# A change to a kernel

A Trainium2 kernel in raw Bass. Each change is traced through the code before it is run; then its result is given, and at the end why.

## The inputs

From the reference program:

~~~python
kernel_name = 'mk_xattn_ffn_d4_seqx_r4_e61f0c'
~~~

The reference program's inputs, by name, type and shape:

~~~text
x: float32 [8, 112, 256]
ctx_512: float32 [8, 375, 128]
L0_xattn_Wq: float32 [256, 256]
L0_xattn_bq: float32 [256]
L0_xattn_Wk: float32 [128, 256]
L0_xattn_bk: float32 [256]
L0_xattn_Wv: float32 [128, 256]
L0_xattn_bv: float32 [256]
L0_xattn_Wo: float32 [256, 256]
L0_xattn_bo: float32 [256]
L0_ffn_Wg: float32 [8, 256, 256]
L0_ffn_Wu: float32 [8, 256, 256]
L0_ffn_Wd: float32 [8, 256, 256]
L0_ffn_Wr: float32 [256, 8]
L0_ffn_temperature: float32 [1]
L1_xattn_ln1_g: float32 [256]
L1_xattn_ln1_b: float32 [256]
L1_xattn_ln2_g: float32 [256]
L1_xattn_ln2_b: float32 [256]
L1_xattn_a1_wq: float32 [16, 256, 32]
L1_xattn_a1_wk: float32 [16, 256, 32]
L1_xattn_a1_wv: float32 [16, 256, 32]
L1_xattn_a1_li1_w: float32 [512, 256]
L1_xattn_a1_li1_b: float32 [256]
L1_xattn_a1_lnx_g: float32 [256]
L1_xattn_a1_lnx_b: float32 [256]
L1_xattn_a1_lny_g: float32 [256]
L1_xattn_a1_lny_b: float32 [256]
L1_xattn_a1_ln3_g: float32 [256]
L1_xattn_a1_ln3_b: float32 [256]
L1_xattn_a1_li2_w: float32 [256, 1024]
L1_xattn_a1_li2_b: float32 [1024]
L1_xattn_a1_li3_w: float32 [1024, 256]
L1_xattn_a1_li3_b: float32 [256]
L1_xattn_a2_wq: float32 [16, 256, 32]
L1_xattn_a2_wk: float32 [16, 128, 32]
L1_xattn_a2_wv: float32 [16, 128, 32]
L1_xattn_a2_li1_w: float32 [512, 256]
L1_xattn_a2_li1_b: float32 [256]
L1_xattn_a2_lnx_g: float32 [256]
L1_xattn_a2_lnx_b: float32 [256]
L1_xattn_a2_lny_g: float32 [128]
L1_xattn_a2_lny_b: float32 [128]
L1_xattn_a2_ln3_g: float32 [256]
L1_xattn_a2_ln3_b: float32 [256]
L1_xattn_a2_li2_w: float32 [256, 1024]
L1_xattn_a2_li2_b: float32 [1024]
L1_xattn_a2_li3_w: float32 [1024, 256]
L1_xattn_a2_li3_b: float32 [256]
L1_ffn_router_w: float32 [64, 256]
L1_ffn_w_gate: float32 [64, 256, 192]
L1_ffn_w_up: float32 [64, 256, 192]
L1_ffn_w_down: float32 [64, 192, 256]
L1_ffn_ws_gate_up: float32 [256, 384]
L1_ffn_ws_down: float32 [192, 256]
L2_xattn_Wq: float32 [256, 256]
L2_xattn_Wkv: float32 [512, 128]
L2_xattn_Wo: float32 [256, 256]
L2_ffn_centroids: float32 [16, 256]
L2_ffn_expert_biases: float32 [16]
L2_ffn_Wr: float32 [16, 256, 256]
L2_ffn_br: float32 [16, 256]
L2_ffn_Ws: float32 [2, 256, 256]
L2_ffn_bs: float32 [2, 256]
L3_xattn_Wq: float32 [256, 256]
L3_xattn_bq: float32 [256]
L3_xattn_Wk: float32 [128, 256]
L3_xattn_bk: float32 [256]
L3_xattn_Wv: float32 [128, 256]
L3_xattn_bv: float32 [256]
L3_ffn_w_gate: int32 [768, 256]
L3_ffn_w_up: int32 [768, 256]
L3_ffn_w_down: int32 [256, 768]
~~~

## The kernel

This version passes the check below. Parts that the changes do not touch are left out, as marked.

~~~python
from contextlib import ExitStack
import concourse.bass as bass
from concourse import mybir
ALU = mybir.AluOpType
ACT = mybir.ActivationFunctionType
F32 = mybir.dt.float32
I32 = mybir.dt.int32
U32 = mybir.dt.uint32
AX_X = mybir.AxisListType.X
NB, TQ, DM = 8, 112, 256
TK, DC, KP = 375, 128, 125
KJ = TK // KP
NT = NB * TQ
NH = 16
# ... lines 15 to 35 left out
WA, WA_N = layout([("q0", 512), ("k0", 256), ("v0", 256), ("o0", 512), ("r0", 16)]
# ... lines 37 to 43 left out
WI_N = 3 * 1536
RING_N = 1280
RA, RA_N = layout([(n, DM) for n in ("bv0", "bo0", "ln1g", "ln1b", "ln2g", "ln2b", "o1b", "g1b", "o2b", "g2b")])
RC, RC_N = layout([(n, DM) for n in ("bs0", "bs1", "bv4")] + [("ebias", DM)])
CO, CO_N = layout([("bq0", 2), ("bk0", 2), ("x1g", 2), ("x1b", 2), ("y1g", 2), ("y1b", 2), ("n1g", 2), ("n1b", 2),
# ... lines 49 to 57 left out
    def by(self, ins):
        self.sent += 1
        ins.then_inc(self.sem, self.step)
    def wait(self, eng, n=1):
        self.skip(eng, n)
        eng.wait_ge(self.sem, self.seen[eng.engine] * self.step)
# ... lines 64 to 67 left out
def build(nc, T):
    x_d = T["x"].rearrange("b t d -> (b t) d")
    ctx_d = T["ctx"].rearrange("b (j p) d -> b p j d", p=KP)
    out_d = T["out"].rearrange("b t d -> (b t) d")
    with ExitStack() as ctx:
# ... lines 73 to 90 left out
        def w(name, a=None, table=WA):
            at, n = table[name]
            v = W[:, at:at + n]
            return v if a is None else v.rearrange("p (a b) -> p a b", a=a)
        def wc(name, a=None):
            return w(name, a, WC)
        def row(name, p=TQ, table=RA, base=WA_N):
            at, n = table[name]
            return W[0:p, base + at:base + at + n]
        INT0 = WC_N
        FLT0 = INT0 + WI_N
        RC0 = FLT0 + WI_N
        RING0 = RC0 + RC_N
# ... lines 104 to 120 left out
        def col(name, c=0, p=128):
            at = CO[name][0] + c
            return cols[0:p, at:at + 1]
# ... lines 124 to 128 left out
        slots = []
        loop_sems = []
        for s in range(2):
            S = Slot()
            S.s = s
            slots.append(S)
# ... lines 135 to 137 left out
            S.ctx_sums, S.ctxT_ready, S.z_ready, S.xn_ready = [
                signal(n) for n in ("ctx_sums", "ctxT_ready", "z_ready", "xn_ready")]
            S.xnT_sums, S.xnT_ready, S.proj_v_sums, S.proj_v_done = [
                signal(n) for n in ("xnT_sums", "xnT_ready", "proj_v_sums", "proj_v_done")]
            S.proj_s_sums, S.proj_s_done, S.score_sums, S.nmax_ready = [
                signal(n) for n in ("proj_s_sums", "proj_s_done", "score_sums", "nmax_ready")]
# ... lines 144 to 162 left out
            S.A, S.B, S.O, S.T = [banks[4 * s + n] for n in range(4)]
# ... lines 164 to 168 left out
            S.ctx = S.oc[0:KP, 0:KJ * DC].rearrange("p (j d) -> p j d", j=KJ)
            S.o = S.oc[0:TQ, :]
            S.yT = f("yT", [128, TK])
            S.kv = f("kv", [128, 4 * TK + KJ * 512])
            S.K = S.kv[:, 0:4 * TK].rearrange("p (c k) -> p c k", c=4)
            S.V = S.kv[:, 4 * TK:].rearrange("p (j n) -> p j n", j=KJ)
# ... lines 175 to 179 left out
            S.Q = f("Q", [128, 4, 4, TQ])
            S.P = f("P", [128, 2, TK])
            S.z = S.P[0:KP, :, :].rearrange("p a b -> p (a b)")[:, 0:KJ * DC].rearrange("p (j d) -> p j d", j=KJ)
            pt = f("PT", [128, 2 * KJ * TQ])
            S.PT = pt[:].rearrange("p (a j t) -> p a j t", a=2, j=KJ)
            S.ctxT = pt[:, 0:TK]
            S.Q1 = pt[:, TK:TK + 2 * TQ].rearrange("p (c t) -> p c t", c=2)
            S.oT = S.kv[:, 4 * TK + KJ * 512 - 4 * TQ:].rearrange("p (c t) -> p c t", c=4)
            S.st, S.mv, S.hv = f("st", [128, 6]), f("mv", [128, KJ, 2]), f("hv", [128, KJ])
            S.rstd, S.nt = f("rstd", [128, KJ]), f("nt", [128, KJ])
            S.nmax, S.rs, S.rinv = f("nmax", [TQ, NH]), f("rs", [TQ, NH]), f("rinv", [TQ, NH])
# ... lines 191 to 200 left out
        def scalar_turns(keys):
            return lambda h: keys == TK and h % 3 == 2
# ... lines 203 to 210 left out
        go = {e.engine: sem(f"go{n}") for n, e in enumerate((nc.sync, nc.tensor, nc.vector, nc.scalar))}
        const_in, vconst = sem("const_in"), sem("vconst")
        first_in, spare_in, notes = sem("first_in"), sem("spare_in"), sem("notes")
        w_in = {n: sem(f"w_in_{n}") for n in ("attn0", "ffn0", "attn1", "attn2", "route1")}
        wc_in, wi_in, w3_ready = sem("wc_in"), sem("wi_in"), sem("w3_ready")
        for S in slots:
# ... lines 217 to 236 left out
        def run_pair(program, *args):
            programs = [program(S, *args) for S in slots]
            kinds = [[] for S in slots]
            while not kinds[0] or kinds[0][-1] is not None:
                todo = [S.s for S in slots]
# ... lines 242 to 248 left out
            assert same == kinds, [(n, a, b) for n, (a, b) in enumerate(zip(same[0], kinds[0])) if a != b][:3]
        block = ctx.enter_context(nc.Block())
        @block.sync
        def _(sp):
# ... lines 253 to 260 left out
            for S in slots:
# ... lines 262 to 267 left out
            with sp.Fori(0, NB // 2) as i:
                for S in slots:
                    sp.wait_ge(S.scattered, i * 16 * TOP1 + 16)
                    S.tok_in.by(sp.dma_start(S.tok[:], T["tokens"][bass.ds(i * 2 * TQ + S.s * TQ, TQ), :]))
                for S in slots:
                    refill(S, x_d, i, 3)
                for S in slots:
                    S.slots_ready.wait(sp)
                    S.stored.by(sp.dma_start(xn1_d[bass.ds(i * 2 * TQ + S.s * TQ, TQ), :], S.xn[:]))
                for S in slots:
                    S.x_ready.wait(sp)
                    S.stored.by(sp.dma_start(xmid_d[bass.ds(i * 2 * TQ + S.s * TQ, TQ), :], S.x[:]))
                for S in slots:
# ... lines 281 to 297 left out
            sp.dma_start(W[:, 0:WC_N], T["wc"]).then_inc(wc_in, 16)
            sp.dma_start(W[:, RC0:RC0 + RC_N], T["rc"].partition_broadcast(128)).then_inc(wc_in, 16)
            for S in slots:
# ... lines 301 to 309 left out
            with sp.Fori(0, NB // 2) as i:
                for S in slots:
                    refill(S, xmid_d, i, 1)
                for S in slots:
                    S.x_ready.wait(sp)
                    S.stored.by(sp.dma_start(out_d[bass.ds(i * 2 * TQ + S.s * TQ, TQ), :], S.x[:]))
                for S in slots:
# ... lines 317 to 320 left out
        def _(pool):
            def release():
# ... lines 323 to 325 left out
                for g in go.values():
                    pool.sem_inc(g, 1)
            zero = slots[0].P[:, 0, 0:NSLOT // 128].bitcast(U32)
# ... lines 329 to 331 left out
            for S in slots:
                half = slice(S.s * NSLOT // 2, (S.s + 1) * NSLOT // 2)
                pool.dma_start(token_d[half].rearrange("(p c) o -> p (c o)", p=128), zero[:, 0:NSLOT // 256]).then_inc(S.scattered, 16)
            for S in slots:
                pool.wait_ge(S.scattered, 16)
            pool.memset(taken[:], 0.0).then_inc(vconst, 1)
            for S in slots:
                pool.memset(S.Q[:], 0.0).then_inc(vconst, 1)
# ... lines 340 to 342 left out
            def note(S, i):
                S.slots_ready.wait(pool)
                S.tok_in.wait(pool)
                at = bass.ds(i * 2 * TOP1 + S.s * TOP1, TOP1)
                pool.tensor_copy(slot_all[:, at], S.slot[:])
                pool.tensor_copy(gate_all[:, at], S.w8[:])
                S.noted.by(pool.tensor_copy(S.myscat[:], S.scat[:]))
                S.noted.wait(pool)
            def scatter(S):
                for k in range(TOP1):
                    pool.indirect_dma_start(
                        token_d, bass.IndirectOffsetOnAxis(ap=S.myscat[:, k:k + 1], axis=0), S.tok[:], None,
# ... lines 355 to 365 stand in the diff
            pool.wait_ge(slots_in, 16)
            def gather(r, at):
# ... lines 368 to 391 left out
            for S in slots:
                fetch(S, S.s)
            restart()
            with pool.Fori(0, NB // 2) as i:
                for S in slots:
# ... lines 397 to 399 left out
            for S in slots:
                pool.wait_ge(S.gathered, 16 * TOP1 * (NB // 2 + 1))
        @block.tensor
        def _(pe):
            def mm(out, pairs, close=True):
                last = None
                for n, (l, r) in enumerate(pairs):
                    last = nc.tensor.matmul(out, l, r, start=n == 0, stop=n == len(pairs) - 1)
                return last
# ... lines 409 to 413 left out
            def transpose_context(S, rows, ready, n):
                if ready:
                    ready.wait(pe, n)
# ... lines 417 to 432 stand in the diff
                wk3 = wk.rearrange("p (c n) -> p c n", c=cchunks)
# ... lines 434 to 440 stand in the diff
                                  [(wq3[:, c, m * 128:(m + 1) * 128], S.xnT[:, c, :]) for c in range(2)])
                    return last
                def k(ms):
                    def make(bank):
                        for n, m in enumerate(ms):
                            last = mm(bank[:, n * keys:(n + 1) * keys],
                                      [(wk3[:, c, m * 128:(m + 1) * 128], con(c, 0, keys)) for c in range(cchunks)])
                        return last
                    return make
                def v(js):
                    def make(bank):
                        for n, j in enumerate(js):
                            a, cnt = rows[j]
                            last = mm(bank[0:cnt, n * NH * D:(n + 1) * NH * D],
# ... lines 455 to 466 stand in the diff
                    c, g, par = (h // 8, (h % 8) // 2, h % 2) if D == 16 else (h // 4, h % 4, 0)
                    bank = [S.A, S.B][n % 2]
                    S.score_sums.by(nc.tensor.matmul(bank[0:TQ, 0:keys], S.Q[:, 2 * par + c, g, :],
                                                     S.K[:, c, 0:keys] if keys == TK else K_self(S)[:, c, :],
                                                     start=True, stop=True))
                by_scalar = scalar_turns(keys)
                def turn(n):
                    S.probs_ready.wait(pe)
                    for j, (a, cnt) in enumerate(rows):
                        last = nc.tensor.transpose(S.T[0:cnt, j * TQ:(j + 1) * TQ], S.P[0:TQ, n % 2, a:a + cnt], ident[0:TQ, 0:TQ])
                    (S.probsT_s_sums if by_scalar(n) else S.probsT_sums).by(last)
                def av(n):
                    h = order[n]
                    (S.probsT_s_ready if by_scalar(n) else S.probsT_ready).wait(pe)
                    last = mm(S.O[0:TQ, h * D:(h + 1) * D],
                              [(S.PT[0:cnt, n % 2, j, :], S.V[0:cnt, j, h * D:(h + 1) * D]) for j, (a, cnt) in enumerate(rows)])
                    if n == NH - 1:
# ... lines 484 to 487 left out
                for n in range(NH):
                    if n >= 1:
                        av(n - 1)
                    turn(n)
                    if n + 2 < NH:
                        score(n + 2)
                    yield "head"
                av(NH - 1)
                yield "av"
                S.o_ready.wait(pe)
                for c in range(nc_):
                    last = nc.tensor.transpose(S.T[:, c * TQ:(c + 1) * TQ], S.o[:, c * 128:(c + 1) * 128], ident[0:TQ, 0:TQ])
                S.oT_sums.by(last)
                yield "turn"
                S.oT_ready.wait(pe)
                wo3 = wo.rearrange("p (c n) -> p c n", c=nc_)
                S.out_sums.by(mm(S.A[0:TQ, 0:DM], [(S.oT[:, c, :], wo3[:, c, :]) for c in range(nc_)]))
                yield "out"
                transpose_x(S)
                yield "turn"
            def gate_up(S, groups, M, g):
                bank = [S.A, S.B][g % 2]
                for n in range(4):
                    wx = groups[g][n // 2]
                    last = mm(bank[0:M, n * TQ:(n + 1) * TQ],
                              [(wx[:, c, (n % 2) * M:(n % 2 + 1) * M], S.xnT[:, c, :]) for c in range(2)])
                S.gu_sums.by(last)
            def glu(S, groups, M, per_group):
                for g in range(len(groups)):
                    S.h_ready.wait(pe)
                    if per_group:
                        if g >= 2:
                            S.acc_done.wait(pe)
                        bank = [S.O, S.T][g % 2]
                        last = mm(bank[0:TQ, 0:DM], [(S.hT[0:M, 2 * (g % 2) + c, :], groups[g][2][0:M, c, :]) for c in range(2)])
                    else:
                        for c in range(2):
                            last = nc.tensor.matmul(S.O[0:TQ, 0:DM], S.hT[0:M, 2 * (g % 2) + c, :], groups[g][2][0:M, c, :],
# ... lines 526 to 529 left out
                    yield "glu"
                if per_group:
                    S.acc_done.skip(pe, 2)
# ... lines 533 to 539 stand in the diff
                    for n in range(4):
                        m = 4 * half + n
                        last = mm([S.A, S.B][half][:, n * TQ:(n + 1) * TQ],
                                  [(w13[:, c, m * 128:(m + 1) * 128], S.xnT[:, c, :]) for c in range(2)])
                    S.f1_sums.by(last)
                yield "f1"
                for half in range(2):
                    S.gelu_ready.wait(pe)
                    for n in range(4):
                        m = 4 * half + n
# ... lines 550 to 555 stand in the diff
                S.xnT_ready.wait(pe)
                w3_ = wr.rearrange("p (c n) -> p c n", c=2)
                S.logit_sums.by(mm(S.O[0:TQ, 0:n], [(S.xnT[:, c, :], w3_[:, c, :]) for c in range(2)]))
            def pair3(v, a):
                return v.rearrange("p (a b) -> p a b", a=a)
            def phase_a(S):
# ... lines 562 to 574 stand in the diff
                gate_up(S, groups, 128, 0)
                gate_up(S, groups, 128, 1)
                yield "logits"
                yield "route"
                yield "route"
# ... lines 580 to 588 stand in the diff
                s3, d3 = w("s1", 2), w("d1", 2)
                shared = [(s3[:, :, 0:F1], s3[:, :, F1:2 * F1], d3)]
                gate_up(S, shared, FH, 0)
# ... lines 592 to 594 left out
                S.pos_sums.by(mm(S.T[0:TQ, 0:E1], [(const("before")[0:TQ, 0:TQ], S.r[1][:]), (ones[:], S.r[3][:])]))
# ... lines 596 to 615 left out
            def expert_gate_up(r, i, n):
# ... lines 617 to 619 left out
                for m in range(4):
                    last = mm(bank[0:FH, m * 128:(m + 1) * 128],
                              [(ewg[r][:, c, m * FH:(m + 1) * FH], eT[r % 2][:, c, :]) for c in range(2)])
                last.then_inc(egu_sums, 1)
            def down(r, i, n):
                pe.wait_ge(eh_ready, i * RING + RING * (n - 1) + r + 1)
                last = mm(banks[4 + r % 2][:, 0:DM], [(eh[r % 2][:, c, :], ewd[r][:, c, :]) for c in range(2)])
# ... lines 627 to 642 left out
            def experts2(S, n):
# ... lines 644 to 647 left out
                bank = [S.B, S.A, S.O, S.T][n % 4]
                if n < E2 // 2:
                    p3 = wc(f"p{n}", 2)
                    S.pair_sums.by(mm(bank[0:TQ, :], [(S.xnT[:, c, :], p3[:, c, :]) for c in range(2)]))
                elif n == E2 // 2:
                    ws = wc("ws", 4)
# ... lines 654 to 675 stand in the diff
                for j in range(KJ):
                    last = nc.tensor.transpose(S.T[0:KP, j * TQ:(j + 1) * TQ], S.P[0:TQ, 0, j * KP:(j + 1) * KP], ident[0:TQ, 0:TQ])
                S.probsT_sums.by(last)
                yield "head"
                S.probsT_ready.wait(pe)
                S.av_sums.by(mm(S.O[0:TQ, 0:DM], [(S.PT[0:KP, 0, j, :], S.V[0:KP, j, 0:DM]) for j in range(KJ)]))
                yield "out"
                transpose_x(S)
                yield "turn"
            def phase_c(S):
# ... lines 686 to 694 stand in the diff
                yield "logits"
                S.gate_ready.wait(pe)
                S.gateT_sums.by(nc.tensor.transpose(S.T[0:E2, 0:TQ], S.r[3][:, 0:E2], ident[0:TQ, 0:TQ]))
                yield "route"
                for n in range(E2 // 2 + 2):
                    if n + 2 < E2 // 2 + 2:
# ... lines 701 to 706 stand in the diff
                pe.wait_ge(w3_ready, 1)
                S.xnT_ready.wait(pe)
# ... lines 709 to 714 left out
                yield "f1"
# ... lines 716 to 725 left out
        def _(act):
            def load(name, a, b):
                act.dma_start(W[:, a:b], T["wa"][:, a:b]).then_inc(w_in[name], 16)
            load("attn0", 0, WA["r0"][0])
            act.dma_start(W[:, WA_N:WA_N + RA_N], T["ra"].partition_broadcast(128)).then_inc(w_in["attn0"], 16)
            act.wait_ge(first_in, 64)
            act.wait_ge(const_in, 32)
            load("ffn0", WA["r0"][0], WA["q1"][0])
# ... lines 734 to 742 stand in the diff
                    S.proj_s_done.by(nc.scalar.activation(out, bank[:, 0:TK], ACT.Identity, bias=bias))
            def softmax(S, heads, nkeys, D):
                order = head_order(D) if heads == NH else [0]
                def exp(n):
                    S.nmax_ready.wait(act)
                    S.probs_ready.by(nc.scalar.activation(
                        S.P[0:TQ, n % 2, 0:nkeys], [S.A, S.B][n % 2][0:TQ, 0:nkeys], ACT.Exp,
                        bias=S.nmax[:, n:n + 1], accum_out=S.rs[:, order[n]:order[n] + 1]))
# ... lines 751 to 754 left out
                for n in range(heads):
                    if by_scalar(n):
                        S.probsT_s_sums.wait(act)
                        S.probsT_s_ready.by(nc.scalar.activation(
                            S.PT[0:KP, n % 2, :, :], S.T[0:KP, 0:KJ * TQ].rearrange("p (j t) -> p j t", j=KJ), ACT.Copy))
# ... lines 760 to 762 left out
                if heads == NH:
                    yield "av"
                    yield "turn"
                yield "out"
                yield "turn"
            def tanh(S, g, M):
                S.gu_sums.wait(act)
                bank = [S.A, S.B][g % 2]
                S.tanh_ready.by(nc.scalar.activation(S.th[0:M, 2 * (g % 2):2 * (g % 2) + 2, :],
                                                     bank[0:M, 0:2 * TQ].rearrange("p (c t) -> p c t", c=2), ACT.Tanh, scale=0.5))
            def glu(S, groups, M):
                for g in range(groups):
                    if g + 2 < groups:
                        tanh(S, g + 2, M)
# ... lines 777 to 783 stand in the diff
                        m = 4 * half + n
                        last = nc.scalar.activation(S.hT[:, m, :], [S.A, S.B][half][:, n * TQ:(n + 1) * TQ], ACT.Gelu,
                                                    bias=col(bias, m))
# ... lines 787 to 799 stand in the diff
                tanh(S, 0, 128)
                tanh(S, 1, 128)
                yield "logits"
                S.logits_ready.wait(act)
                nc.scalar.activation(S.r[2][:, 0:E0], S.r[0][:, 0:E0], ACT.Exp, scale=-1.0 / 0.1)
                S.exp_ready.by(nc.scalar.activation(S.r[3][:, 0:E0], S.r[0][:, 0:E0], ACT.Exp, scale=-1.0 / 0.3))
                yield "route"
                yield "route"
                yield from glu(S, E0, 128)
# ... lines 809 to 817 stand in the diff
                S.exp_ready.by(nc.scalar.activation(S.r[0][:], S.O[0:TQ, 0:E1], ACT.Exp, bias=S.sc[:, 0:1], accum_out=S.sc[:, 1:2]))
                tanh(S, 0, FH)
# ... lines 820 to 829 left out
            def expert(r, i):
                act.wait_ge(egu_sums, i * RING + r + 1)
                nc.scalar.activation(eth[r % 2], banks[2 + r % 2][0:FH, 0:256].rearrange("p (c t) -> p c t", c=2),
                                     ACT.Tanh, scale=0.5).then_inc(etanh, 1)
            def output(r, i):
                act.wait_ge(ey_sums, i * RING + r + 1)
                act.wait_ge(y_out[r], i * 16 + 16)
                nc.scalar.activation(ey[r], banks[4 + r % 2][:, 0:DM], ACT.Copy).then_inc(ey_ready, 1)
# ... lines 838 to 847 left out
            for r in range(RING):
                if r + 1 < RING:
                    expert(r + 1, E1 // RING - 1)
# ... lines 851 to 859 stand in the diff
                yield "logits"
# ... lines 861 to 869 stand in the diff
                yield "f1"
                down = glu(S, 3, 128)
# ... lines 872 to 878 left out
        def _(v):
# ... lines 880 to 886 left out
            def inverse_std(S, p, n):
                var, hv, y, t = S.mv[0:p, 0:n, 1], S.hv[0:p, 0:n], S.rstd[0:p, 0:n], S.nt[0:p, 0:n]
                yield from then(S, v.tensor_scalar(hv, var, EPS, 0.5, ALU.add, ALU.mult))
                yield from then(S, v.tensor_scalar(y.bitcast(I32), hv.bitcast(I32), -0.5, MAGIC, ALU.mult, ALU.add))
# ... lines 891 to 904 left out
            def turned_x(S, affine=()):
                S.xnT_sums.wait(v)
                if not affine:
                    last = v.tensor_copy(S.xnT[:], S.T[:, 0:2 * TQ].rearrange("p (c t) -> p c t", c=2))
                for dst, g, b in affine:
# ... lines 910 to 916 stand in the diff
                        lanes = slice(32 * g, 32 * g + 32)
                        for par, side in enumerate(("even", "odd")):
                            side = cols[lanes, CO[side][0]:CO[side][0] + 1]
# ... lines 920 to 938 stand in the diff
                src = bank[0:p, 0:len(js) * width].rearrange("p (j n) -> p j n", j=len(js))
                dst = S.V[0:p, js[0]:js[-1] + 1, 0:width]
                if bias is None:
                    last = v.tensor_copy(dst, src)
                else:
                    for n in range(len(js)):
                        last = v.tensor_tensor(dst[:, n, :], src[:, n, :], bias, ALU.add)
                S.proj_v_done.by(last)
            def heads(S, D, nkeys, nheads=NH):
                rows = [(0, nkeys)] if nkeys == TQ else [(j * KP, KP) for j in range(KJ)]
                p = rows[0][1]
                def nmax(h):
                    S.score_sums.wait(v)
                    S.nmax_ready.by(v.tensor_reduce(S.nmax[:, h:h + 1], [S.A, S.B][h % 2][0:TQ, 0:nkeys], AX_X, ALU.max, negate=True))
                def turned(h):
                    S.probsT_sums.wait(v)
                    if nkeys == TQ:
                        last = v.tensor_tensor(S.PT[0:TQ, h % 2, 0, :], S.T[0:TQ, 0:TQ], const("after")[0:TQ, 0:TQ], ALU.mult)
                    else:
                        last = v.tensor_copy(S.PT[0:p, h % 2, :, :], S.T[0:p, 0:KJ * TQ].rearrange("p (j t) -> p j t", j=KJ))
# ... lines 959 to 971 left out
            def attention_end(S, D):
                n = NH * D
                S.o_ready.by(v.tensor_tensor(S.o[:, 0:n].rearrange("p (h d) -> p h d", h=NH),
                                             S.O[0:TQ, 0:n].rearrange("p (h d) -> p h d", h=NH),
                                             S.rinv[:].unsqueeze(2).broadcast_to([TQ, NH, D]), ALU.mult))
# ... lines 977 to 980 left out
                yield "turn"
                S.out_sums.wait(v)
            def glu(S, groups, M, per_group, weights=None):
                def added(g):
                    S.down_sums.wait(v)
                    if per_group:
                        ins = v.scalar_tensor_tensor(S.x[:], [S.O, S.T][g % 2][0:TQ, 0:DM], weights[:, g:g + 1], S.x[:], ALU.mult, ALU.add)
                        S.acc_done.by(ins)
                        S.acc_done.wait(v)
                    elif g == groups - 1:
                        now(v.tensor_tensor(S.x[:], S.x[:], S.O[0:TQ, 0:DM], ALU.add))
                for g in range(groups):
                    bank = [S.A, S.B][g % 2]
# ... lines 994 to 996 left out
                    now(v.scalar_tensor_tensor(a, S.th[0:M, 2 * (g % 2):2 * (g % 2) + 2, :], 1.0, gate, ALU.add, ALU.mult))
# ... lines 998 to 1014 left out
            def reduce(S, out, src):
                yield from then(S, v.tensor_reduce(out, src, AX_X, ALU.add))
            def route0(S):
# ... lines 1018 to 1020 left out
                S.logits_ready.by(v.tensor_scalar(r0, S.O[0:TQ, 0:E0], rtemp[:], None, ALU.mult))
                yield "logits"
                S.exp_ready.wait(v)
                yield from then(S, v.tensor_scalar(r1, r1, 0.5, 0.5, ALU.mult, ALU.add))
# ... lines 1025 to 1040 left out
                yield from then(S, v.scalar_tensor_tensor(S.w8[:], r3, c(0), S.w8[:], ALU.mult, ALU.add))
# ... lines 1042 to 1046 left out
            def route1(S):
                S.logit_sums.wait(v)
                S.logits_ready.by(v.tensor_reduce(S.sc[:, 0:1], S.O[0:TQ, 0:E1], AX_X, ALU.max, negate=True))
# ... lines 1050 to 1058 left out
                ins = v.tensor_tensor(taken[:], taken[:], S.r[1][:], ALU.add)
# ... lines 1060 to 1068 left out
                yield from then(S, v.scalar_tensor_tensor(S.r[2][:], S.T[0:TQ, 0:E1], float(E1), S.r[0][:], ALU.mult, ALU.add))
                yield from then(S, v.tensor_tensor(S.r[2][:], S.r[2][:], const("iota")[0:TQ, :], ALU.add))
# ... lines 1071 to 1079 left out
            def add_row(S, dst, bank, name, base):
                yield from then(S, v.tensor_tensor(dst, bank[0:TQ, 0:DM], base, ALU.add))
                if name:
                    yield from then(S, v.tensor_tensor(dst, dst, row(name), ALU.add))
            def block1(S, n, keys):
                yield from heads(S, 32, keys)
                yield from attention_end(S, 32)
                yield from add_row(S, S.xo[:], S.A, f"o{n}b", S.x1[:])
# ... lines 1088 to 1090 left out
                yield "turn"
                yield "f1"
                S.f2_sums.wait(v)
                yield from add_row(S, S.xo[:], S.O, f"g{n}b", S.xo[:])
                yield from then(S, v.tensor_tensor(S.xo[:], S.xo[:], S.x1[:], ALU.add))
            def own_norm(S, src, g, b):
                yield from then(S, (yield from normalise(S, src, S.x1[:])))
                yield from then(S, v.tensor_tensor(S.x1[:], S.x1[:], row(g), ALU.mult))
# ... lines 1099 to 1104 stand in the diff
                yield from inverse_std(S, KP, KJ)
                for j in range(KJ):
# ... lines 1107 to 1115 stand in the diff
                yield "end"
# ... lines 1117 to 1125 stand in the diff
                S.xin_free.wait(v)
                yield from then(S, v.tensor_tensor(S.x[:], S.x[:], row("bo0"), ALU.add))
# ... lines 1128 to 1130 left out
                yield "turn"
# ... lines 1132 to 1137 left out
                yield "turn"
                queries(S, 32, None, 32.0 ** -0.5)
                values(S, [0], 512, S.O, TQ)
# ... lines 1141 to 1155 stand in the diff
                yield from glu(S, 1, FH, False)
                S.x_ready.by(v.tensor_copy(S.sc[:, 0:1], S.x[:, 0:1]))
# ... lines 1158 to 1161 left out
            v.reciprocal(rtemp[:], col("temp", p=TQ)).then_inc(rtemp_ready, 1)
# ... lines 1163 to 1167 left out
            def rows(r, i, n):
                v.wait_ge(eT_sums, i * RING + RING * (n - 1) + r + 1)
                v.tensor_copy(eT[r % 2], banks[r % 2][:, 0:256].rearrange("p (c t) -> p c t", c=2)).then_inc(eT_ready, 1)
            def hidden(r, i):
                gate, up = [banks[2 + r % 2][0:FH, n * 256:(n + 1) * 256].rearrange("p (c t) -> p c t", c=2) for n in range(2)]
                v.wait_ge(etanh, i * RING + r + 1)
                v.scalar_tensor_tensor(ea[r % 2], eth[r % 2], 1.0, gate, ALU.add, ALU.mult).then_inc(ea_ready, 1)
                v.wait_ge(ea_ready, i * RING + r + 1)
                v.scalar_tensor_tensor(eh[r % 2], ea[r % 2], 0.5, up, ALU.mult, ALU.mult).then_inc(eh_ready, 1)
            rows(0, 0, 1)
            rows(1, 0, 1)
            with v.Fori(0, E1 // RING - 1) as i:
                for r in range(RING):
                    hidden(r, i)
                    rows((r + 2) % RING, i, 1 + (r + 2) // RING)
            for r in range(RING):
                hidden(r, E1 // RING - 1)
                if r + 2 < RING:
                    rows(r + 2, E1 // RING - 1, 1)
# ... lines 1187 to 1190 left out
            def route2(S):
                r0, r1, r3 = S.r[0], S.r[1], S.r[3]
                S.logit_sums.wait(v)
                yield from then(S, v.tensor_tensor(r1[:, 0:E2], S.O[0:TQ, 0:E2], row("ebias", TQ, RC, RC0)[:, 0:E2], ALU.add))
# ... lines 1195 to 1202 left out
                S.gateT_sums.wait(v)
                S.gateT_ready.by(v.tensor_copy(S.gT[:], S.T[0:E2, 0:TQ]))
# ... lines 1205 to 1210 stand in the diff
                for k in range(1, TOP1):
                    ins = v.scalar_tensor_tensor(S.x[:], S.y8[:, k, :], S.myw[:, k:k + 1], S.x[:], ALU.mult, ALU.add)
                    if k < TOP1 - 1:
# ... lines 1214 to 1228 stand in the diff
                yield from norm(S, S.x[:])
                yield "out"
                turned_x(S)
                yield "turn"
                yield from route2(S)
                x = S.x[:]
                for n in range(E2 // 2 + 2):
                    bank = [S.B, S.A, S.O, S.T][n % 4][0:TQ, :]
                    S.pair_sums.wait(v)
                    if n < E2 // 2:
                        e = 2 * n
                        yield from then(S, v.scalar_tensor_tensor(x, bank[:, 0:DM], S.r[3][:, e:e + 1], x, ALU.mult, ALU.add))
                        S.pair_done.by(v.scalar_tensor_tensor(x, bank[:, DM:], S.r[3][:, e + 1:e + 2], x, ALU.mult, ALU.add))
                        S.pair_done.wait(v)
                    elif n == E2 // 2:
                        S.pair_done.by(v.tensor_tensor(S.xo[:], bank[:, 0:DM], row("bs0", TQ, RC, RC0), ALU.add))
                        S.pair_done.wait(v)
                        yield from then(S, v.tensor_tensor(S.xo[:], S.xo[:], row("bs1", TQ, RC, RC0), ALU.add))
                        yield from then(S, v.scalar_tensor_tensor(x, S.xo[:], 0.5, x, ALU.mult, ALU.add))
                    else:
                        S.pair_done.by(v.tensor_tensor(x, x, bank[:, 0:DM], ALU.add))
# ... lines 1250 to 1260 stand in the diff
                yield "out"
                turned_x(S)
                yield "turn"
                yield "f1"
# ... lines 1265 to 1273 left out
def kernel(**inputs):
# ... lines 1275 to 1299 left out
    wc = [chunks(g["L2_xattn_Wq"].T), chunks(g["L2_xattn_Wkv"].T[:, 0:DM]), chunks(g["L2_xattn_Wkv"].T[:, DM:]),
          chunks(g["L2_xattn_Wo"].T), chunks(g["L2_ffn_centroids"].T)]
    wc += [chunks(np.concatenate([wr[2 * e], wr[2 * e + 1]], 1)) for e in range(E2 // 2)]
    wc += [chunks(g["L2_ffn_Ws"][n].T) for n in range(2)]
    br = np.zeros((128, DM), np.float32)
    br[0:E2] = g["L2_ffn_br"]
    wc += [br, chunks(g["L3_xattn_Wq"]), g["L3_xattn_Wk"], g["L3_xattn_Wv"]]
# ... lines 1307 to 1322 left out
    arrays = {
        "x": np.concatenate([g["x"], np.zeros_like(g["x"][0:2])]),
        "ctx": np.concatenate([g["ctx_512"], np.zeros_like(g["ctx_512"][0:2])]),
        "wa": np.concatenate(wa, 1), "wc": np.concatenate(wc, 1), "wi": np.concatenate(wi, 1),
# ... lines 1327 to 1334 left out
    assert arrays["wa"].shape[1] == WA_N and arrays["wc"].shape[1] == WC_N and arrays["cols"].shape[1] == CO_N
# ... lines 1336 to 1340 left out
    return run(nc, [arrays], core_ids=[0]).results[0]["out"]
~~~

## The check

Each version is built for the chip and then run in the instruction-level simulator with its race detector on. The run must end, and the outputs must be finite and agree with the reference within bounds. A version can fail by a data race, a semaphore race, a deadlock, NaN or inf, wrong values, a read of memory that it has not written, or a refusal by the build. The simulator fills memory that was never written with NaN and refuses most reads of bytes that still belong to an earlier tile.

## Change 1, to the kernel above

~~~diff
--- before.py
+++ after.py
@@ -355,11 +355,11 @@
                         bounds_check=NSLOT - 1, oob_is_err=False).then_inc(S.scattered, 16)
             restart()
             with pool.Fori(0, NB // 2) as i:
-                note(slots[0], i)
-                scatter(slots[0])
-                note(slots[1], i)
+                for S in slots:
+                    note(S, i)
                 release()
-                scatter(slots[1])
+                for S in slots:
+                    scatter(S)
             for S in slots:
                 pool.wait_ge(S.scattered, 16 * TOP1 * (NB // 2) + 16)
             pool.dma_start(expert_tokens, token_d.rearrange("(p e) o -> p (e o)", e=E1)).then_inc(slots_in, 16)
@@ -417,16 +417,24 @@
                 for j in range(KJ):
                     last = nc.tensor.transpose(S.T[:, j * KP:(j + 1) * KP], rows[:, j, :], ident[0:KP, 0:KP])
                 S.ctx_sums.by(last)
-            def project(S, results):
-                for n, make in enumerate(results):
-                    done, sums = [(S.proj_v_done, S.proj_v_sums), (S.proj_s_done, S.proj_s_sums)][n % 2]
-                    if n >= 4:
-                        done.wait(pe)
-                    sums.by(make([S.A, S.B, S.O, S.T][n % 4]))
-                nv, ns = (len(results) + 1) // 2, len(results) // 2
-                S.proj_v_done.wait(pe, min(nv, 2))
-                S.proj_s_done.wait(pe, min(ns, 2))
-            def attention(S, D, wq, wk, wv, wo, context, keys):
+            def from_context(S, k, v):
+                S.proj_s_sums.by(k([0])(S.A))
+                S.proj_s_sums.by(k([1])(S.B))
+                S.proj_v_sums.by(v([0, 1])(S.O))
+            def from_rows(S, q, v):
+                S.xnT_ready.wait(pe)
+                S.proj_s_done.wait(pe)
+                S.proj_v_sums.by(q(S.A))
+                S.proj_s_done.wait(pe)
+                S.proj_v_sums.by(v([2])(S.B))
+                S.proj_v_done.wait(pe, 3)
+            def from_context_wide(S, k, v):
+                for n, make in enumerate([k([0]), k([1]), k([2]), k([3]), v([0]), v([1]), v([2])]):
+                    if n >= 3:
+                        S.proj_s_done.wait(pe)
+                    S.proj_s_sums.by(make([S.A, S.B, S.T][n % 3]))
+                S.proj_s_done.wait(pe, 2)
+            def attention_weights(S, D, wq, wk, wv, wo, context, keys):
                 nc_ = NH * D // 128
                 rows = [(0, keys)] if keys == TQ else [(j * KP, KP) for j in range(KJ)]
                 cchunks = 1 if wk.shape[1] == NH * D else 2
@@ -434,7 +442,6 @@
                 wv3 = wv.rearrange("p (c n) -> p c n", c=cchunks)
                 wq3 = wq.rearrange("p (c n) -> p c n", c=2)
                 con = (lambda c, a, n: context[:, a:a + n]) if cchunks == 1 else (lambda c, a, n: context[:, c, a:a + n])
-                S.xnT_ready.wait(pe)
                 def q(bank):
                     for m in range(nc_):
                         last = mm(bank[:, m * TQ:(m + 1) * TQ],
@@ -455,12 +462,25 @@
                                       [(con(c, a, cnt), wv3[:, c, :]) for c in range(cchunks)])
                         return last
                     return make
+                return q, k, v
+            def attention(S, D, wq, wk, wv, wo, context, keys):
+                nc_ = NH * D // 128
+                rows = [(0, keys)] if keys == TQ else [(j * KP, KP) for j in range(KJ)]
+                q, k, v = attention_weights(S, D, wq, wk, wv, wo, context, keys)
                 if keys == TQ:
-                    project(S, [q, k(range(nc_)), v([0])])
+                    S.xnT_ready.wait(pe)
+                    S.proj_v_sums.by(q(S.A))
+                    S.proj_s_sums.by(k(range(nc_))(S.B))
+                    S.proj_v_sums.by(v([0])(S.O))
+                    S.proj_v_done.wait(pe, 2)
+                    S.proj_s_done.wait(pe)
                 elif D == 16:
-                    project(S, [q, k([0]), v([0, 1]), k([1]), v([2])])
+                    from_rows(S, q, v)
                 else:
-                    project(S, [q, k([0]), v([0]), k([1]), v([1]), k([2]), v([2]), k([3])])
+                    S.xnT_ready.wait(pe)
+                    S.proj_v_sums.by(q(S.B))
+                    S.proj_v_done.wait(pe)
+                    S.proj_s_done.wait(pe, 2)
                 order = head_order(D)
                 def score(n):
                     h = order[n]
@@ -533,7 +553,7 @@
                 yield "end"
                 transpose_x(S)
                 yield "turn"
-            def mlp(S, w1, w2):
+            def mlp(S, w1, w2, context=None):
                 S.xnT_ready.wait(pe)
                 w13, w23 = w1.rearrange("p (c n) -> p c n", c=2), w2.rearrange("p (c n) -> p c n", c=8)
                 for half in range(2):
@@ -550,6 +570,10 @@
                         last = nc.tensor.matmul(S.O[0:TQ, 0:DM], S.hT[:, m, :], w23[:, m, :], start=m == 0, stop=m == 7)
                 S.f2_sums.by(last)
                 yield "f2"
+                if context:
+                    pe.wait_ge(w_in["attn2"], 16)
+                    from_context_wide(S, *attention_weights(S, *context)[1:])
+                yield "context"
                 transpose_x(S)
                 yield "turn"
             def logits(S, wr, n):
@@ -562,13 +586,16 @@
                 transpose_context(S, S.ctx, None, 0)
                 yield "ctx"
                 S.ctxT_ready.wait(pe)
+                pe.wait_ge(w_in["attn0"], 32)
+                layer0 = 16, w("q0"), w("k0"), w("v0"), w("o0"), S.ctxT, TK
+                from_context(S, *attention_weights(S, *layer0)[1:])
+                yield "context"
                 transpose_context(S, S.z, S.z_ready, 1)
                 yield "end"
                 S.ctxT_ready.wait(pe)
                 transpose_x(S)
                 yield "turn"
-                pe.wait_ge(w_in["attn0"], 32)
-                yield from attention(S, 16, w("q0"), w("k0"), w("v0"), w("o0"), S.ctxT[:], TK)
+                yield from attention(S, *layer0)
                 pe.wait_ge(w_in["ffn0"], 16)
                 logits(S, w("r0"), E0)
                 groups = [tuple(pair3(w(f"e{e}")[:, n * 512:(n + 1) * 512], 2) for n in range(3)) for e in range(E0)]
@@ -580,9 +607,9 @@
                 yield from glu(S, groups, 128, True)
                 pe.wait_ge(w_in["attn1"], 16)
                 yield from attention(S, 32, w("q1"), w("k1"), w("v1"), w("o1"), S.ynT[:], TQ)
-                yield from mlp(S, w("f1"), w("g1"))
-                pe.wait_ge(w_in["attn2"], 16)
-                yield from attention(S, 32, w("q2"), w("k2"), w("v2"), w("o2"), S.yT[:], TK)
+                cross = 32, w("q2"), w("k2"), w("v2"), w("o2"), S.yT, TK
+                yield from mlp(S, w("f1"), w("g1"), cross)
+                yield from attention(S, *cross)
                 yield from mlp(S, w("f2"), w("g2"))
                 pe.wait_ge(w_in["route1"], 16)
                 logits(S, w("r1"), E1)
@@ -654,22 +681,24 @@
                     S.pair_sums.by(mm(bank[0:TQ, 0:DM], [(S.xnT[:, c % 2, :], ws[:, c, :]) for c in range(4)]))
                 else:
                     S.pair_sums.by(mm(bank[0:TQ, 0:DM], [(S.gT[:], wc("br")[0:E2, :])]))
-            def attention_one(S):
-                S.xnT_ready.wait(pe)
+            def one_head_weights(S):
                 wq, wk, wv = wc("q4", 2), wc("k4"), wc("v4")
                 def q(bank):
                     for m in range(2):
                         last = mm(bank[:, m * TQ:(m + 1) * TQ],
                                   [(wq[:, c, m * 128:(m + 1) * 128], S.xnT[:, c, :]) for c in range(2)])
                     return last
-                k = lambda m: lambda bank: mm(bank[:, 0:TK], [(wk[:, m * 128:(m + 1) * 128], S.yT[:])])
+                k = lambda ms: lambda bank: mm(bank[:, 0:TK], [(wk[:, ms[0] * 128:(ms[0] + 1) * 128], S.yT[:])])
                 def v(js):
                     def make(bank):
                         for n, j in enumerate(js):
                             last = mm(bank[0:KP, n * DM:(n + 1) * DM], [(S.yT[:, j * KP:(j + 1) * KP], wv)])
                         return last
                     return make
-                project(S, [q, k(0), v([0, 1]), k(1), v([2])])
+                return q, k, v
+            def attention_one(S):
+                q, k, v = one_head_weights(S)
+                from_rows(S, q, v)
                 S.score_sums.by(mm(S.A[0:TQ, 0:TK], [(S.Q1[:, c, :], S.K[:, c, :]) for c in range(2)]))
                 yield "proj"
                 S.probs_ready.wait(pe)
@@ -686,9 +715,12 @@
                 transpose_context(S, S.ctx, None, 0)
                 yield "ctx"
                 S.ctxT_ready.wait(pe)
+                layer2 = 16, wc("q3"), wc("k3"), wc("v3"), wc("o3"), S.yT, TK
+                from_context(S, *attention_weights(S, *layer2)[1:])
+                yield "context"
                 transpose_x(S)
                 yield "turn"
-                yield from attention(S, 16, wc("q3"), wc("k3"), wc("v3"), wc("o3"), S.yT[:], TK)
+                yield from attention(S, *layer2)
                 logits(S, wc("c2"), E2)
                 experts2(S, 0)
                 experts2(S, 1)
@@ -701,6 +733,8 @@
                         experts2(S, n + 2)
                     yield "pair"
                 S.pair_done.wait(pe, 4)
+                from_context(S, *one_head_weights(S)[1:])
+                yield "context"
                 transpose_x(S)
                 yield "turn"
                 yield from attention_one(S)
@@ -734,9 +768,8 @@
             load("attn1", WA["q1"][0], WA["q2"][0])
             load("attn2", WA["q2"][0], WA["r1"][0])
             load("route1", WA["r1"][0], WA_N)
-            def keys(S, nk, out, bias):
+            def keys(S, bank, out, bias):
                 S.proj_s_sums.wait(act)
-                bank = [S.B, S.T][nk % 2]
                 if bias is None:
                     S.proj_s_done.by(nc.scalar.activation(out, bank[:, 0:TK], ACT.Copy))
                 else:
@@ -777,7 +810,11 @@
                     yield "glu"
                 yield "end"
                 yield "turn"
-            def gelu(S, bias):
+            def both_keys(S, bias):
+                for m in range(2):
+                    keys(S, [S.A, S.B][m], S.K[:, m, :], bias and col(bias, m))
+                yield "context"
+            def gelu(S, bias, context=False):
                 for half in range(2):
                     S.f1_sums.wait(act)
                     for n in range(4):
@@ -787,13 +824,20 @@
                     S.gelu_ready.by(last)
                 yield "f1"
                 yield "f2"
+                if context:
+                    for m in range(4):
+                        keys(S, [S.A, S.B, S.T][m % 3], S.K[:, m, :], None)
+                    for j in range(KJ):
+                        S.proj_s_sums.wait(act)
+                        S.proj_s_done.by(nc.scalar.activation(
+                            S.V[0:KP, j, :], [S.A, S.B, S.T][(4 + j) % 3][0:KP, :], ACT.Copy))
+                yield "context"
                 yield "turn"
             def phase_a(S):
                 yield "ctx"
+                yield from both_keys(S, "bk0")
                 yield "end"
                 yield "turn"
-                for m in range(2):
-                    keys(S, m, S.K[:, m, :], col("bk0", m))
                 yield from softmax(S, NH, TK, 16)
                 S.logits_ready.wait(act)
                 S.exp_ready.by(nc.scalar.activation(S.r[1][:, 0:E0], S.r[0][:, 0:E0], ACT.Tanh, scale=0.5))
@@ -809,9 +853,7 @@
                 S.proj_s_sums.wait(act)
                 S.proj_s_done.by(nc.scalar.activation(K_self(S), S.B[:, 0:4 * TQ].rearrange("p (c t) -> p c t", c=4), ACT.Copy))
                 yield from softmax(S, NH, TQ, 32)
-                yield from gelu(S, "f1b")
-                for m in range(4):
-                    keys(S, m, S.K[:, m, :], None)
+                yield from gelu(S, "f1b", True)
                 yield from softmax(S, NH, TK, 32)
                 yield from gelu(S, "f2b")
                 S.logits_ready.wait(act)
@@ -851,9 +893,8 @@
                 output(r, E1 // RING - 1)
             def phase_c(S):
                 yield "ctx"
-                yield "turn"
-                for m in range(2):
-                    keys(S, m, S.K[:, m, :], None)
+                yield from both_keys(S, None)
+                yield "turn"
                 yield from softmax(S, NH, TK, 16)
                 S.logits_ready.wait(act)
                 S.exp_ready.by(nc.scalar.activation(S.r[0][:, 0:E2], S.r[1][:, 0:E2], ACT.Exp, bias=S.sc[:, 0:1], accum_out=S.sc[:, 1:2]))
@@ -861,9 +902,8 @@
                 yield "route"
                 for n in range(E2 // 2 + 2):
                     yield "pair"
-                yield "turn"
-                for m in range(2):
-                    keys(S, m, S.K[:, m, :], col("bk4", m))
+                yield from both_keys(S, "bk4")
+                yield "turn"
                 yield from softmax(S, 1, TK, DM)
                 tanh(S, 0, 128)
                 tanh(S, 1, 128)
@@ -910,7 +950,8 @@
                     for c in range(2):
                         last = v.tensor_scalar(dst[:, c, :], S.T[:, c * TQ:(c + 1) * TQ], col(g, c), col(b, c), ALU.mult, ALU.add)
                 S.xnT_ready.by(last)
-            def queries(S, D, bias, scale):
+            def queries(S, D, bias, scale, bank=None):
+                bank = S.A if bank is None else bank
                 S.proj_v_sums.wait(v)
                 if D == 16:
                     for g in range(4):
@@ -920,19 +961,19 @@
                             if bias:
                                 for c in range(2):
                                     at = CO[bias][0] + c
-                                    last = v.tensor_scalar(S.Q[lanes, 2 * par + c, g, :], S.A[lanes, c * TQ:(c + 1) * TQ],
+                                    last = v.tensor_scalar(S.Q[lanes, 2 * par + c, g, :], bank[lanes, c * TQ:(c + 1) * TQ],
                                                            cols[lanes, at:at + 1], side, ALU.add, ALU.mult)
                             else:
                                 last = v.tensor_scalar(S.Q[lanes, 2 * par:2 * par + 2, g, :],
-                                                       S.A[lanes, 0:2 * TQ].rearrange("p (c t) -> p c t", c=2), side, None, ALU.mult)
+                                                       bank[lanes, 0:2 * TQ].rearrange("p (c t) -> p c t", c=2), side, None, ALU.mult)
                 elif D == 32:
                     for g in range(4):
                         lanes = slice(32 * g, 32 * g + 32)
-                        last = v.tensor_scalar(S.Q[lanes, :, g, :], S.A[lanes, 0:4 * TQ].rearrange("p (c t) -> p c t", c=4),
+                        last = v.tensor_scalar(S.Q[lanes, :, g, :], bank[lanes, 0:4 * TQ].rearrange("p (c t) -> p c t", c=4),
                                                scale, None, ALU.mult)
                 else:
                     for c in range(2):
-                        last = v.tensor_scalar(S.Q1[:, c, :], S.A[:, c * TQ:(c + 1) * TQ], col(bias, c), None, ALU.add)
+                        last = v.tensor_scalar(S.Q1[:, c, :], bank[:, c * TQ:(c + 1) * TQ], col(bias, c), None, ALU.add)
                 S.proj_v_done.by(last)
             def values(S, js, width, bank, p, bias=None):
                 S.proj_v_sums.wait(v)
@@ -1099,6 +1140,8 @@
                 yield from then(S, v.tensor_tensor(S.x1[:], S.x1[:], row(b), ALU.add))
                 yield from norm(S, S.x1[:])
             def phase_a(S):
+                S.ctx_sums.wait(v)
+                S.ctxT_ready.by(v.tensor_copy(S.ctxT[:], S.T[:, 0:TK]))
                 for j in range(KJ):
                     yield from then(S, v.bn_stats(S.st[0:KP, :], S.ctx[:, j, :]))
                     yield from then(S, v.bn_aggr(S.mv[0:KP, j, :], S.st[0:KP, :]))
@@ -1107,9 +1150,8 @@
                     ins = v.tensor_scalar(S.z[:, j, :], S.ctx[:, j, :], S.mv[0:KP, j, 0:1], S.rstd[0:KP, j:j + 1],
                                           ALU.subtract, ALU.mult)
                 S.z_ready.by(ins)
-                S.ctx_sums.wait(v)
-                S.ctxT_ready.by(v.tensor_copy(S.ctxT[:], S.T[:, 0:TK]))
                 yield "ctx"
+                yield "context"
                 yield from norm(S, S.xin[:])
                 S.ctx_sums.wait(v)
                 S.ctxT_ready.by(v.tensor_scalar(S.yT[:], S.T[:, 0:TK], col("y2g"), col("y2b"), ALU.mult, ALU.add))
@@ -1117,9 +1159,9 @@
                 turned_x(S)
                 yield "turn"
                 v.wait_ge(w_in["attn0"], 32)
+                values(S, [0, 1], DM, S.O, KP, row("bv0", KP))
                 queries(S, 16, "bq0", 0.25)
-                values(S, [0, 1], DM, S.O, KP, row("bv0", KP))
-                values(S, [2], DM, S.A, KP, row("bv0", KP))
+                values(S, [2], DM, S.B, KP, row("bv0", KP))
                 yield from heads(S, 16, TK)
                 yield from attention_end(S, 16)
                 S.xin_free.by(v.tensor_tensor(S.x[:], S.A[0:TQ, 0:DM], S.xin[:], ALU.add))
@@ -1141,15 +1183,15 @@
                 yield from block1(S, 1, TQ)
                 yield from own_norm(S, S.xo[:], "ln2g", "ln2b")
                 yield "f2"
+                yield "context"
                 turned_x(S, [(S.xnT, "x2g", "x2b")])
                 yield "turn"
-                queries(S, 32, None, 32.0 ** -0.5)
-                for j in range(KJ):
-                    values(S, [j], 512, [S.O, S.A][j % 2], KP)
+                queries(S, 32, None, 32.0 ** -0.5, S.B)
                 yield from block1(S, 2, TK)
                 yield from then(S, v.tensor_tensor(S.x[:], S.x[:], S.xo[:], ALU.add))
                 yield from norm(S, S.x[:])
                 yield "f2"
+                yield "context"
                 turned_x(S)
                 yield "turn"
                 yield from route1(S)
@@ -1205,6 +1247,8 @@
                 yield from then(S, v.tensor_tensor(S.x[:], S.x[:], S.xn[:], ALU.add))
                 yield "route"
             def phase_c(S, i):
+                S.ctx_sums.wait(v)
+                S.ctxT_ready.by(v.tensor_copy(S.yT[:], S.T[:, 0:TK]))
                 v.wait_ge(S.gathered, i * 16 * TOP1 + 16 * TOP1)
                 S.xin_free.by(v.scalar_tensor_tensor(S.x[:], S.y8[:, 0, :], S.myw[:, 0:1], S.xin[:], ALU.mult, ALU.add))
                 S.xin_free.wait(v)
@@ -1214,15 +1258,14 @@
                         yield from then(S, ins)
                 S.y8_free.by(ins)
                 S.y8_free.wait(v)
-                S.ctx_sums.wait(v)
-                S.ctxT_ready.by(v.tensor_copy(S.yT[:], S.T[:, 0:TK]))
                 yield from norm(S, S.x[:])
                 yield "ctx"
+                yield "context"
                 turned_x(S)
                 yield "turn"
+                values(S, [0, 1], DM, S.O, KP)
                 queries(S, 16, None, 0.25)
-                values(S, [0, 1], DM, S.O, KP)
-                values(S, [2], DM, S.A, KP)
+                values(S, [2], DM, S.B, KP)
                 yield from heads(S, 16, TK)
                 yield from attention_end(S, 16)
                 yield from add_row(S, S.x[:], S.A, None, S.x[:])
@@ -1250,11 +1293,12 @@
                         S.pair_done.wait(v)
                         yield from norm(S, x)
                     yield "pair"
+                yield "context"
                 turned_x(S)
                 yield "turn"
+                values(S, [0, 1], DM, S.O, KP, row("bv4", KP, RC, RC0))
                 queries(S, DM, "bq4", None)
-                values(S, [0, 1], DM, S.O, KP, row("bv4", KP, RC, RC0))
-                values(S, [2], DM, S.A, KP, row("bv4", KP, RC, RC0))
+                values(S, [2], DM, S.B, KP, row("bv4", KP, RC, RC0))
                 yield from heads(S, DM, TK, 1)
                 yield from then(S, v.scalar_tensor_tensor(S.x[:], S.O[0:TQ, 0:DM], S.rinv[:, 0:1], S.x[:], ALU.mult, ALU.add))
                 yield from norm(S, S.x[:])
~~~

### Trace

1. Hunks in the diff's order.
 - Pool: both `note` calls, then `release()`, then both `scatter` calls; touches `myscat`, `tok`, `scattered`.
 - PE: `project` is replaced by `from_context` (banks A, B, O), `from_rows` (A, B) and `from_context_wide` (A, B, T); semaphores `proj_s_sums/done`, `proj_v_sums/done`.
 - PE: `attention_weights` is split from `attention`; the three branches get new waits.
 - PE: `mlp` gains a context argument; `phase_a` and `phase_c` call the context projections early; `attention_one` uses `from_rows`.
 - ACT: `keys` takes a bank; `both_keys` is new; `gelu` evacuates K and V for the wide case; phases reordered with "context" yields.
 - DVE: `queries` takes a bank; `ctxT`/`yT` copies move to the phase start; `values` and `queries` swap order; `values(S, [2], ...)` reads B; the wide `values` loop is removed.

2. Pool. Could the second `note` overwrite something still in use, now that scatters come later? `note(S, i)` waits `S.tok_in`, which SP issues only after `sp.wait_ge(S.scattered, i * 16 * TOP1 + 16)`. For i=1 that means all TOP1 scatters of that slot's trip 0 have landed, so the indirect DMAs no longer read `myscat` or `tok`. Each slot has its own buffers. What `release` resets is in left-out lines; the moved scatter of slot 0 now stands where slot 1's already stood, and its own semaphore carries a running count with `i`. No fault is visible.

3. Layer 0, `from_context`. PE waits `ctxT_ready`, then k([0]) to A gives `proj_s_sums` 1, k([1]) to B gives 2, v([0,1]) to O gives `proj_v_sums` 1. ACT's `both_keys` reads A then B, raising `proj_s_done` to 1 and 2. `from_rows`: wait for 1, q into A (`proj_v_sums` 2); wait for 2, v([2]) into B (3); `proj_v_done.wait(pe, 3)`. DVE reads O for 1, A for 2, B for 3, in exactly that order. Sent 2 and waited 2 on `proj_s_done`; 3 and 3 on `proj_v_done`. Balanced, and each bank is evacuated before it is rewritten.

4. `ctxT` is `pt[:, 0:TK]`, shared with `S.PT`. Does v([2]) still find it intact? The first PT writes come from DVE's `turned` or ACT's `by_scalar` branch, each behind a PE transpose queued after v([2]) and after `proj_v_done.wait(pe, 3)`. `z` lies in `S.P`; the transposes of `z` precede any `exp` of the same trip. The second transpose into T follows `ctxT_ready`, so the first T copy is over. Weights: `pe.wait_ge(w_in["attn0"], 32)` moved ahead of the first matmul. These are sound.

5. Layer 1, self attention. PE: q(A) and v([0])(O) raise `proj_v_sums` by 2, k(B) raises `proj_s_sums` by 1; waits 2 and 1. ACT copies `K_self` from B once; DVE reads A then O. For `proj_s_done` the running totals of one trip are now 3 sent, 3 waited by PE.

6. Layer 2, the wide case. The list is `[k([0]), k([1]), k([2]), k([3]), v([0]), v([1]), v([2])]`, seven results. Banks by `n % 3`: A, B, T, A, B, T, A. Producers of `proj_s_done` on ACT: `for m in range(4): keys(...)` gives 4, `for j in range(KJ)` with KJ=375/125=3 gives 3, with banks `[(4 + j) % 3]` = B, T, A, matching. Seven increments.
 PE waits: `if n >= 3: S.proj_s_done.wait(pe)` fires for n=3, 4, 5, 6, that is four. Then `S.proj_s_done.wait(pe, 2)` brings six: results 0 to 5 are out, so T and B are free and only result 6 in A is outstanding. `transpose_x` into T is therefore safe.

7. Then `attention(S, *cross)` with D=32, keys=TK takes the `else` branch: `S.xnT_ready.wait(pe)`, q into B, `S.proj_v_done.wait(pe)`, `S.proj_s_done.wait(pe, 2)`. One completion is outstanding, yet two are demanded. Adding up: 4 + 2 + 2 = 8 waits against 7 increments; over the trip 3 + 8 = 11 against 3 + 7 = 10.

8. Is there an eleventh increment anywhere to meet it? `wait` advances `seen` by n through `skip` and emits `wait_ge(seen * step)`, so the threshold is cumulative. The printed `proj_s_done.by` sites are those in `keys`, the `K_self` copy, and the V copies in `gelu`. After the wide evacuation, the next ones in slot order belong to the next trip's `both_keys`, or to phase C. Both wait first on `proj_s_sums`, which PE emits only after passing this point. The second slot has its own signals. Could an unused earlier completion be in hand? The removed `project` had 8 results there: `proj_s` waits at n=5 and 7 plus `min(4, 2)` = 4 for 4 keys, exactly balanced, so no credit existed; steps 3 and 5 leave none either.

9. Does anything else break the wait? After PE stops, ACT's `softmax` for layer 2 needs `nmax_ready`, DVE's `nmax` needs `score_sums`, and PE's scores come after the stuck wait. ACT cannot run on to the next trip. PE, DVE and ACT all halt in the first trip. A semaphore reset by `release` (left out) would only lower the count. Whether the left-out lines of the signal class compare totals is unseen; the printed `by` and `wait` do not.

10. Remaining places. Phase C layer 3: `from_context` and `from_rows` give 2 against 2 and 3 against 3 again. `attention_one`: `pair_done.wait(pe, 4)` precedes `from_context` and covers the last four banks, so A, B and O are free. The lambda `k` now takes `ms[0]`, matching `k([0])`. `wq`, `wk`, `wv` are handed out through `one_head_weights`; q reads `xnT` only when called. The yields "context" line up on PE, ACT and DVE in each phase, and `gelu(S, "f2b")` also yields it, as `mlp` does without a context. The ACT V copy, PSUM to SBUF, is legal: the Trainium skill's PSUM page lets ScalarE read PSUM.

11. `S.V` now receives the whole of layer 2 from ACT while `oT` shares its tail (kv columns 2588 to 3036, inside V's third block). Layer 1's last read of `oT` is the `out_sums` matmul, before `mlp`, and ACT follows via `f1_sums`. No race there.

12. Weighing. The `proj_s_done` shortage is certain on every schedule and arises in the first trip of the first loop, before any output. No earlier race, operand fault or unwritten read was found on the way to it. The forecast is a hang: PE waits for an eleventh completion that no engine will post.

Verdict before the run: it deadlocks (chance of passing: 4 in 100).

### Result

The version deadlocked.

~~~text
DeadlockException: Deadlock detected!
simulate(): machine quiescent with 65 timeline(s) still parked — deadlock:
  core 0 I-1562: parked on SemWait { wait: SyncWait { sync_type: semaphore, id: 109, ant_name: Some("proj_s_done_0"), wait_mode: sem_ge_imm, wait_value: Some(11), wait_reg: None }, receive_overhead_ns: 29 }
  core 0 I-2976: parked on SemWait { wait: SyncWait { sync_type: semaphore, id: 111, ant_name: Some("nmax_ready_0"), wait_mode: sem_ge_imm, wait_value: Some(33), wait_reg: None }, receive_overhead_ns: 8 }
[cut]
~~~

## Trying a fix

Step 7 found it: `proj_s_done_0` is parked at 11 against ten increments, and `nmax_ready_0` at 33 is layer 2's first `exp`, behind it. The later wait must ask for one; in `from_context_wide` two are needed to free T for `transpose_x`.

~~~diff
--- before.py
+++ after.py
@@ -481,5 +481,5 @@
                     S.proj_v_sums.by(q(S.B))
                     S.proj_v_done.wait(pe)
-                    S.proj_s_done.wait(pe, 2)
+                    S.proj_s_done.wait(pe)
                 order = head_order(D)
                 def score(n):
~~~

Seven waits now meet seven completions, ten against ten over a trip. Six free B and T before `transpose_x` and q; the seventh frees A before the first score and shows that K and V are complete. The other printed counts balance. The remaining risk is a fault that the hang hid: buffers laid out in left-out lines may share bytes with K, V or `yT`, which are now written earlier. Chance of passing: 84 in 100.

The patched version passed the check.

The passing run confirms that the wait in the `else` branch asked for one completion too many, and that the buffers in left-out lines, which the forecast held open, raised no fault in the simulator; the patched version was not run on a chip. The patch cures the fault: the wait still orders the copy out of bank A before the first score. It gives up no overlap and no part of the change, and the printed code shows no other place to mend.

## Why change 1 failed

The rule is in the code: `wait` adds n to a cumulative target and emits `wait_ge`, so the waits of both helpers together may ask for no more than ACT posts. Before the change `project` held all the waits and took its closing ones from `len(results)`, so they could not exceed the posts. A chip would hang too, since its engines synchronise only through semaphores and nothing else would raise this one.

The trace in hindsight. Steps 6 to 8 decided it, and they hold. Step 8's reading of `skip` rests on a body left out, and step 2 leaves the effect of `release` to unseen lines; the target that the message prints confirms the cumulative count and the first-trip total. Step 9's doubt about builder totals is settled: the build accepted the program and the simulator found the hang. The patched version passes with the `note`/`scatter` order, the `oT` overlap and the bank reuse of steps 2, 10 and 11; for a chip these are not run.

To carry over. When the waits on one completion semaphore are divided among pieces of code, recount them all against the posts across those pieces, since a cumulative `wait_ge` target one too high hangs where nothing later can post.
